# A change to a kernel

A Trainium2 kernel in raw Bass. Each change is traced through the code before it is run; then its result is given, and at the end why.

## The inputs

From the reference program:

~~~python
kernel_name = 'mk_rec_standalone_d1_rec_r8_c379e7'
_drawn_inputs = setup_inputs
def setup_inputs(seed: int=0):
    np.random.seed(seed)
    _w = jnp.asarray
    def _rec_inputs():
        import jax
        import jax.numpy as jnp
        _rk = jax.random.key(seed)
        r_x = -0.000292821 + 1.00034 * jax.random.normal(jax.random.fold_in(_rk, 1), (512, 64, 32), jnp.float32)
        return r_x
    r_x = _rec_inputs()
    def _L0_rec_setup():
        import jax, jax.numpy as jnp
        import numpy as np
        B, F, E = (256, 64, 32)
        H1, H2 = (64, 64)
        def _cin_layer(x0, hidden, W, b, n_fields, h_prev):
            Wr = W.reshape(W.shape[0], n_fields, h_prev)
            z = jnp.einsum('ofh,bef,beh->boe', Wr, x0, hidden) + b[:, None]
            return jax.nn.relu(z)
        key = jax.random.key(seed)
        k_x, k_w1, k_b1, k_w2, k_b2 = jax.random.split(key, 5)
        x = jax.random.normal(k_x, (B, F, E), dtype=jnp.float32)
        lim1 = float(np.sqrt(6.0 / (F * F + 2 * H1)))
        W1 = jax.random.uniform(k_w1, (2 * H1, F * F), jnp.float32, -lim1, lim1)
        b1 = jnp.zeros((2 * H1,), jnp.float32)
        lim2 = float(np.sqrt(6.0 / (F * H1 + H2)))
        W2 = jax.random.uniform(k_w2, (H2, F * H1), jnp.float32, -lim2, lim2)
        b2 = jnp.zeros((H2,), jnp.float32)
        return {'x': x, 'W1': W1, 'b1': b1, 'W2': W2, 'b2': b2}
    _L0_rec_all = _L0_rec_setup()
    _L0_rec_in = {k: v for k, v in _L0_rec_all.items() if k in ('W1', 'b1', 'W2', 'b2')}
    del _L0_rec_all
    return {'r_x': r_x, 'L0_rec_W1': _L0_rec_in['W1'], 'L0_rec_b1': _L0_rec_in['b1'], 'L0_rec_W2': _L0_rec_in['W2'], 'L0_rec_b2': _L0_rec_in['b2']}
def setup_inputs(seed=0):
    import zlib
    import numpy as np
    out = dict(_drawn_inputs(seed))
    spreads = {'L0_rec_b1': (0.0, 0.1), 'L0_rec_b2': (0.0, 0.1)}
    factors = {}
    for name, (base, spread) in spreads.items():
        noise = np.random.default_rng([zlib.crc32(name.encode()), seed]).standard_normal(out[name].shape)
        drawn = base * np.exp(spread * noise) if base else spread * noise
        out[name] = jnp.asarray(drawn.astype(out[name].dtype))
    for name, factor in factors.items():
        out[name] = (out[name] * factor).astype(out[name].dtype)
    return out
~~~

## The kernel

This version passes the check below.

~~~python
import concourse.bass as bass
from concourse import mybir
from contextlib import ExitStack
F = 64
O1, O2 = 128, 64
E = 32
W = 512
BT = W // E
NT = 8
NC1, NC2 = 2, 4
K1 = NC1 * NT
SLOTS = 3
NS = 6
PAIR = 2
X_RING, H_RING, L_RING = 3, 6, 6
G = 4
KW = NS * PAIR
HG = NT // G
NB = (NC2 - 1) * HG
NP = HG
RING = 3
STEP = 1 + NB
PE_1 = [("h", 0), ("h", 1), ("l", 0), ("w", 0), ("l", 1), ("h", 2), ("l", 2), ("h", 3), ("l", 3), ("h", 4),
        ("h", 5), ("l", 4), ("l", 5), ("far", 0)]
PE_FIRST = [("h", 0), ("h", 1), ("l", 0), ("l", 1), ("h", 2), ("h", 3), ("l", 2), ("l", 3), ("h", 4), ("h", 5),
            ("l", 4), ("w", 0), ("l", 5), ("far", 0)]
PE_2 = [("b", 0), ("b", 1), ("p", 0), ("b", 2), ("b", 3), ("p", 1), ("b", 4), ("b", 5)]
DVE_ORDER = [("x", 3), ("w", 0), ("x", 4), ("b", 0), ("join", 0), ("x", 5), ("b", 1), ("b", 2), ("sums", 0),
             ("next x", 0), ("next far", 0), ("b", 3), ("next x", 1), ("b", 4), ("next x", 2), ("b", 5)]
ACT_ORDER = [("h", 3), ("h", 4), ("take z2", 0), ("h", 5), ("next v", 0), ("relu z2", 0), ("take z1", 0), ("next h", 0), ("next far", 0),
             ("load v", 0), ("turn", 1), ("next h", 1), ("turn", 2), ("next h", 2), ("turn", 3)]
X_FIRST = 3
W1_PARTS = [(0, 2), (2, 6), (6, KW), (KW, K1 + 1)]
R_PARTS = [(0, 2), (2, 4), (4, NT)]
def build(nc, turned, dup, w1, w1_swapped, w2, parity, b1, b2, out_direct, out_second):
    f32 = mybir.dt.float32
    f32r = mybir.dt.float32r
    ALU = mybir.AluOpType
    ACT = mybir.ActivationFunctionType
    AX = mybir.AxisListType
    tiles = turned.shape[0]
    LOOPS = (tiles - 2) // SLOTS
    assert 1 + SLOTS * LOOPS == tiles - 1
    assert SLOTS * STEP % RING == 0 and SLOTS * NS % X_RING == 0 and NS % H_RING == 0 and NS % L_RING == 0
    ctx = ExitStack()
    with ctx:
        def sb(name, shape, dtype=f32):
            return ctx.enter_context(nc.sbuf_tensor(name, shape, dtype))
        def pb(name, shape):
            return ctx.enter_context(nc.psum_tensor(name, shape, f32))
        def sem(name):
            return ctx.enter_context(nc.semaphore(name))
        R = sb("R", [128, SLOTS, NT, W])
        V = sb("V", [128, NC1, W])
        w1_hi = sb("w1_hi", [128, KW, O1], f32r)
        w1_lo = sb("w1_lo", [128, KW, O1], f32r)
        w1_whole = sb("w1_whole", [128, K1 + 1 - KW, O1])
        w1_far_hi = sb("w1_far_hi", [64, O1], f32r)
        w1_far_r = sb("w1_far_r", [64, O1])
        w1_far = sb("w1_far", [64, O1], f32r)
        w2_sb = sb("w2_sb", [128, NC2 * NT, O2])
        parity_sb = sb("parity_sb", [128, 2])
        b1_sb = sb("b1_sb", [O1, 1])
        b2_sb = sb("b2_sb", [2 * O2, 1])
        x1 = sb("x1", [128, X_RING, PAIR, W])
        x1_hi = sb("x1_hi", [128, H_RING, PAIR, W], f32r)
        x1_lo = sb("x1_lo", [128, L_RING, PAIR, W], f32r)
        z = sb("z", [128, RING, G, W])
        zp = sb("zp", [128, NP, G, W])
        far = sb("far", [64, W])
        far_hi = sb("far_hi", [64, W], f32r)
        far_lo = sb("far_lo", [64, W], f32r)
        hid = sb("hid", [128, W])
        Hd = sb("Hd", [128, SLOTS, W])
        low_half = sb("low_half", [128, W])
        joined = sb("joined", [128, W])
        rows = sb("rows", [128, W])
        sums = sb("sums", [128, tiles + 1, BT])
        Vp = pb("Vp", [128, NC1, W])
        Hp = pb("Hp", [128, NC2 - 1, W])
        acc1 = pb("acc1", [O1, W])
        acc2 = pb("acc2", [2 * O2, W])
        z_flat = z[:].rearrange("p r g w -> p (r g w)")
        w1_raw = z_flat[:, 0:(K1 + 1) * O1].rearrange("p (k o) -> p k o", o=O1)
        w1_other = z_flat[:, (K1 + 1) * O1:2 * (K1 + 1) * O1].rearrange("p (k o) -> p k o", o=O1)
        b1_loaded = sem("b1_loaded")
        w1_loaded = [sem(f"w1_loaded{i}") for i in range(len(W1_PARTS))]
        w2_loaded = sem("w2_loaded")
        w1_summed = sem("w1_summed")
        w1_rounded = sem("w1_rounded")
        w1_ready = sem("w1_ready")
        r_loaded = [sem(f"r_loaded{s}") for s in range(SLOTS)]
        first_loaded = [sem(f"first_loaded{i}") for i in range(len(R_PARTS) - 1)] + [r_loaded[0]]
        v_loaded = sem("v_loaded")
        v_ready = sem("v_ready")
        h_ready = sem("h_ready")
        hid_ready = sem("hid_ready")
        hd_loaded = sem("hd_loaded")
        direct_ready = sem("direct_ready")
        low_half_ready = sem("low_half_ready")
        joined_ready = sem("joined_ready")
        second_ready = sem("second_ready")
        rows_summed = sem("rows_summed")
        far_made = sem("far_made")
        far_hi_made = sem("far_hi_made")
        far_lo_made = sem("far_lo_made")
        w1_far_ready = sem("w1_far_ready")
        z_made = sem("z_made")
        z_used = sem("z_used")
        x_made = sem("x_made")
        hi_made = sem("hi_made")
        hi_used = sem("hi_used")
        lo_made = sem("lo_made")
        lo_used = sem("lo_used")
        zp_made = sem("zp_made")
        zp_used = sem("zp_used")
        z1_done = sem("z1_done")
        stored = sem("stored")
        block = ctx.enter_context(nc.Block())
        def times(n, k, count, more=0):
            return n * (SLOTS * count) + (k * count + more)
        def tile(n, k):
            return times(n, k, 1)
        def is_first(n, k):
            return isinstance(n, int) and (n, k) == (0, 0)
        def is_last(n, k):
            return isinstance(n, int) and tile(n, k) == tiles - 1
        def rounds(n, k):
            return n + k // SLOTS + 1
        def w_group(n, k):
            return 0 if is_first(n, k) else times(n, k, STEP, 1 - STEP)
        def b_group(n, k, b):
            return times(n, k, STEP, (1 if is_last(n, k) else 2) + b)
        def buffer(group, k, *more):
            return group(0, k, *more) % RING
        def exists(n, k):
            return not isinstance(n, int) or tile(n, k) < tiles
        def steps(engine, step, loops=LOOPS):
            step(0, 0)
            with engine.Fori(0, loops) as n:
                for k in range(1, 1 + SLOTS):
                    step(n, k)
            for n in range(loops, LOOPS):
                for k in range(1, 1 + SLOTS):
                    step(n, k)
        @block.sync
        def _(sp):
            def load(n, k):
                s = k % SLOTS
                sp.dma_start(R[:, s, :, :],
                             bass.AP(tensor=turned.tensor, offset=times(n, k, 156 * W),
                                     ap=[[W, 128], [4 * W, NT], [1, W]])).then_inc(r_loaded[s], 16)
            def reload(n, k):
                sp.wait_ge(z_used, b_group(n, k - SLOTS, NB))
                load(n, k)
            def load_w1(part):
                first, end = W1_PARTS[part]
                for raw, source in ((w1_raw, w1), (w1_other, w1_swapped)):
                    sp.dma_start(raw[:, first:end, :], source[:, first:end, :]).then_inc(w1_loaded[part], 16)
            def load_first(part):
                t, end = R_PARTS[part]
                sp.dma_start(R[:, 0, t:end, :],
                             bass.AP(tensor=turned.tensor, offset=4 * t * W,
                                     ap=[[W, 128], [4 * W, end - t], [1, W]])).then_inc(first_loaded[part], 16)
            sp.dma_start(parity_sb[:], parity).then_inc(w1_loaded[0], 16)
            load_w1(0)
            load_first(0)
            load_first(1)
            load_w1(1)
            load_first(2)
            load_w1(2)
            load_w1(3)
            sp.dma_start(b1_sb[:], b1).then_inc(b1_loaded, 16)
            sp.wait_ge(hi_made, 3)
            load(0, 1)
            sp.dma_start(w2_sb[:], w2).then_inc(w2_loaded, 16)
            sp.dma_start(b2_sb[:], b2).then_inc(w2_loaded, 16)
            load(0, 2)
            loads = (tiles - SLOTS) // SLOTS
            with sp.Fori(1, 1 + loads) as n:
                for k in range(SLOTS):
                    reload(n, k)
            for k in range((tiles - SLOTS) % SLOTS):
                reload(1 + loads, k)
            sp.wait_ge(rows_summed, tiles)
            sp.dma_start(out_direct, sums[0:64, 0:tiles, :]).then_inc(stored, 16)
            sp.wait_ge(rows_summed, tiles + 1)
            sp.dma_start(out_second, sums[64:128, 1:tiles + 1, :]).then_inc(stored, 16)
            sp.wait_ge(stored, 32)
        @block.scalar
        def _(act):
            def load_v(n, k):
                if not is_first(n, k):
                    act.wait_ge(v_ready, tile(n, k))
                    act.wait_ge(far_made, tile(n, k))
                act.dma_start(V[:], bass.AP(tensor=dup.tensor, offset=times(n, k, 160 * W),
                                            ap=[[W, 128], [32 * W, NC1], [1, W]])).then_inc(v_loaded, 16)
            def copy_v(n, k):
                act.wait_ge(v_loaded, times(n, k + 1, 16))
                if not is_first(n, k):
                    act.wait_ge(x_made, times(n, k, NS))
                    act.wait_ge(z_made, 1 if isinstance(n, int) and k == 1 else times(n, k - 1, STEP, 2 - STEP))
                nc.scalar.activation(Vp[:], V[:], ACT.Copy).then_inc(v_ready, 1)
            def turn_h(n, k, c):
                if c == 1:
                    act.wait_ge(hd_loaded, times(n, k + 1, 32))
                if not is_first(n, k):
                    act.wait_ge(z_made, b_group(n, k - 1, c * HG))
                size = 64 if c == 2 else 32
                for q in range(0, 128, size):
                    to = (q + 32 * c) % 128
                    last = nc.scalar.activation(Hp[to:to + size, c - 1, :], Hd[q:q + size, k % SLOTS, :], ACT.Copy)
                last.then_inc(h_ready, 1)
            def high_part(n, k, s):
                act.wait_ge(x_made, times(n, k, NS, s + 1))
                if not is_first(n, k):
                    act.wait_ge(hi_used, times(n, k, NS, s + 1 - H_RING))
                nc.scalar.activation(x1_hi[:, s % H_RING, :, :], x1[:, (k * NS + s) % X_RING, :, :],
                                     ACT.Copy).then_inc(hi_made, 1)
            def take_z1(n, k):
                act.wait_ge(z1_done, tile(n, k + 1))
                if not is_first(n, k):
                    act.wait_ge(hd_loaded, times(n, k, 32))
                nc.scalar.activation(hid[64:128, :], acc1[64:128, :], ACT.Relu,
                                     bias=b1_sb[64:128, :]).then_inc(hid_ready, 1)
                if not is_first(n, k):
                    act.wait_ge(rows_summed, tile(n, k))
                nc.scalar.activation(rows[0:64, :], acc1[0:64, :], ACT.Relu,
                                     bias=b1_sb[0:64, :]).then_inc(direct_ready, 1)
                act.wait_ge(hid_ready, tile(n, k + 1))
                for r in range(2):
                    act.dma_start(Hd[r::2, k % SLOTS, :], hid[64:128, :]).then_inc(hd_loaded, 16)
            def far_high_part(n, k):
                act.wait_ge(far_made, tile(n, k + 1))
                if not is_first(n, k):
                    act.wait_ge(z1_done, tile(n, k))
                nc.scalar.activation(far_hi[:], far[:], ACT.Copy).then_inc(far_hi_made, 1)
            def take_z2(n, k):
                act.wait_ge(z_used, b_group(n, k, NB))
                nc.scalar.activation(low_half[64:128, :], acc2[0:64, :], ACT.Copy).then_inc(low_half_ready, 1)
            def relu_z2(n, k):
                act.wait_ge(joined_ready, tile(n, k + 1))
                act.wait_ge(rows_summed, tile(n, k + 1))
                nc.scalar.activation(rows[64:128, :], joined[64:128, :], ACT.Relu,
                                     bias=b2_sb[64:128, :]).then_inc(second_ready, 1)
            def step(n, k):
                for what, number in ACT_ORDER:
                    if what == "h" and not is_first(n, k):
                        high_part(n, k + 1, number)
                    if what == "next h" and exists(n, k + 2):
                        high_part(n, k + 2, number)
                    if what == "next v" and exists(n, k + 2):
                        copy_v(n, k + 2)
                    if what == "take z1":
                        take_z1(n, k + 1)
                    if what == "load v" and exists(n, k + 3):
                        load_v(n, k + 3)
                    if what == "next far" and exists(n, k + 2):
                        far_high_part(n, k + 2)
                    if what == "take z2" and not is_first(n, k):
                        take_z2(n, k - 1)
                    if what == "relu z2" and not is_first(n, k):
                        relu_z2(n, k - 1)
                    if what == "turn":
                        turn_h(n, k + 1, number)
            def round_w1(part):
                act.wait_ge(w1_summed, part + 1)
                if part == len(W1_PARTS) - 1:
                    nc.scalar.activation(w1_far_hi[:], w1_whole[0:64, K1 - KW, :], ACT.Copy).then_inc(w1_rounded, 1)
                else:
                    some = slice(*W1_PARTS[part])
                    nc.scalar.activation(w1_hi[:, some, :], w1_raw[:, some, :], ACT.Copy).then_inc(w1_rounded, 1)
            load_v(0, 0)
            copy_v(0, 0)
            round_w1(0)
            high_part(0, 0, 0)
            high_part(0, 0, 1)
            load_v(0, 1)
            round_w1(1)
            high_part(0, 0, 2)
            high_part(0, 0, 3)
            round_w1(2)
            high_part(0, 0, 4)
            round_w1(3)
            high_part(0, 0, 5)
            far_high_part(0, 0)
            act.wait_ge(b1_loaded, 16)
            copy_v(0, 1)
            for s in range(X_FIRST):
                high_part(0, 1, s)
            take_z1(0, 0)
            high_part(0, 1, 3)
            far_high_part(0, 1)
            turn_h(0, 0, 1)
            load_v(0, 2)
            high_part(0, 1, 4)
            turn_h(0, 0, 2)
            high_part(0, 1, 5)
            turn_h(0, 0, 3)
            act.wait_ge(w2_loaded, 32)
            steps(act, step, LOOPS - 1)
            n, k = LOOPS, 1
            take_z2(n, k - 1)
            relu_z2(n, k - 1)
            take_z2(n, k)
            relu_z2(n, k)
        @block.vector
        def _(dve):
            def v_copy(c, count):
                return Vp[:, NC1 - 1 - c, :].unsqueeze(1).to_broadcast([128, count, W])
            def split_products(n, k, s):
                if s == 0:
                    dve.wait_ge(v_ready, tile(n, k + 1))
                if is_first(n, k) and s * PAIR in (0, 2, 4):
                    dve.wait_ge(first_loaded[s], 16)
                elif not is_first(n, k) and s == 0:
                    dve.wait_ge(r_loaded[k % SLOTS], 16 * rounds(n, k))
                if not is_first(n, k) or s >= X_RING:
                    dve.wait_ge(lo_made, times(n, k, NS, s + 1 - X_RING))
                c, t = divmod(s * PAIR, NT)
                nc.vector.tensor_tensor(x1[:, (k * NS + s) % X_RING, :, :], v_copy(c, PAIR),
                                        R[:, k % SLOTS, t:t + PAIR, :], ALU.mult).then_inc(x_made, 1)
            def whole_products(n, k):
                if not is_first(n, k):
                    free = w_group(n, k) - RING + 1
                    if not isinstance(n, int) or free > 0:
                        dve.wait_ge(z_used, free)
                c, t = divmod(KW, NT)
                nc.vector.tensor_tensor(z[:, buffer(w_group, k), :, :], v_copy(c, G),
                                        R[:, k % SLOTS, t:t + G, :], ALU.mult).then_inc(z_made, 1)
            def layer2_products(n, k, b):
                c, half = divmod(b, HG)
                if half == 0:
                    dve.wait_ge(h_ready, times(n, k, NC2 - 1, c + 1))
                if not is_first(n, k) or b_group(n, k, b) >= RING:
                    dve.wait_ge(z_used, b_group(n, k, b) - RING + 1)
                nc.vector.tensor_tensor(z[:, (b_group(0, k, b) - (1 if is_last(n, k) else 0)) % RING, :, :],
                                        Hp[:, c, :].unsqueeze(1).to_broadcast([128, G, W]),
                                        R[:, k % SLOTS, half * G:(half + 1) * G, :], ALU.mult).then_inc(z_made, 1)
            def far_products(n, k):
                if not is_first(n, k):
                    dve.wait_ge(far_lo_made, tile(n, k))
                nc.vector.tensor_tensor(far[:], Vp[0:64, NC1 - 1, :], V[64:128, NC1 - 1, :],
                                        ALU.mult).then_inc(far_made, 1)
            def join_z2(n, k):
                dve.wait_ge(low_half_ready, tile(n, k + 1))
                if not is_first(n, k):
                    dve.wait_ge(second_ready, tile(n, k))
                nc.vector.tensor_tensor(joined[64:128, :], acc2[64:128, :], low_half[64:128, :],
                                        ALU.add).then_inc(joined_ready, 1)
            def sum_rows(n, k, part):
                nc.vector.tensor_reduce(sums[part, bass.ds(tile(n, k), 1), :].rearrange("p o b -> p (o b)"),
                                        rows[part, :].rearrange("p (b e) -> p b e", e=E),
                                        AX.X, ALU.add).then_inc(rows_summed, 1)
            def step(n, k):
                for what, number in DVE_ORDER:
                    if what == "x" and not is_last(n, k):
                        split_products(n, k + 1, number)
                    if what == "next x" and exists(n, k + 2):
                        split_products(n, k + 2, number)
                    if what == "w" and not is_last(n, k):
                        whole_products(n, k + 1)
                    if what == "b":
                        layer2_products(n, k, number)
                    if what == "next far" and exists(n, k + 2):
                        far_products(n, k + 2)
                    if what == "join" and not is_first(n, k):
                        join_z2(n, k - 1)
                    if what == "sums":
                        dve.wait_ge(direct_ready, tile(n, k + 1))
                        if not is_first(n, k):
                            dve.wait_ge(second_ready, tile(n, k))
                        sum_rows(n, k, slice(0, 64 if is_first(n, k) else 128))
            def sum_w1(part):
                first, end = W1_PARTS[part]
                dve.wait_ge(w1_loaded[part], 48 if part == 0 else 32)
                if part == 0:
                    nc.vector.scalar_tensor_tensor(out=w1_raw[:, 0, :], in0=w1_other[:, 0, :],
                                                   scalar=parity_sb[:, 0:1], in1=w1_raw[:, 0, :],
                                                   op0=ALU.mult, op1=ALU.add)
                    first = 1
                to = w1_whole[:] if part == len(W1_PARTS) - 1 else w1_raw[:, first:end, :]
                nc.vector.tensor_tensor(to, w1_raw[:, first:end, :], w1_other[:, first:end, :],
                                        ALU.add).then_inc(w1_summed, 1)
            def low_w1(part):
                dve.wait_ge(w1_rounded, part + 1)
                dve.wait_ge(w1_summed, part + 1)
                some = slice(*W1_PARTS[part])
                nc.vector.tensor_tensor(w1_lo[:, some, :], w1_raw[:, some, :], w1_hi[:, some, :].bitcast(f32),
                                        ALU.subtract).then_inc(w1_ready, 1)
            sum_w1(0)
            split_products(0, 0, 0)
            low_w1(0)
            split_products(0, 0, 1)
            far_products(0, 0)
            sum_w1(1)
            low_w1(1)
            split_products(0, 0, 2)
            split_products(0, 0, 3)
            sum_w1(2)
            low_w1(2)
            split_products(0, 0, 4)
            sum_w1(3)
            dve.wait_ge(w1_summed, 4)
            dve.wait_ge(w1_ready, 3)
            split_products(0, 0, 5)
            whole_products(0, 0)
            nc.vector.tensor_scalar(w1_far_r[:], w1_whole[0:64, K1 - KW, :], parity_sb[0:64, 0:1], None,
                                    ALU.mult).then_inc(w1_far_ready, 1)
            dve.wait_ge(w1_rounded, len(W1_PARTS))
            dve.wait_ge(w1_far_ready, 1)
            nc.vector.scalar_tensor_tensor(out=w1_far[:], in0=w1_far_hi[:].bitcast(f32), scalar=parity_sb[0:64, 1:2],
                                           in1=w1_far_r[:], op0=ALU.mult, op1=ALU.add).then_inc(w1_far_ready, 1)
            for s in range(X_FIRST):
                split_products(0, 1, s)
            far_products(0, 1)
            steps(dve, step, LOOPS - 1)
            step(LOOPS, 1)
            join_z2(LOOPS, 1)
            dve.wait_ge(second_ready, tiles)
            sum_rows(LOOPS, 2, slice(64, 128))
        @block.gpsimd
        def _(pool):
            def far_low_part(n, k):
                pool.wait_ge(far_hi_made, tile(n, k + 1))
                nc.gpsimd.tensor_tensor(far_lo[:], far[:], far_hi[:].bitcast(f32), ALU.subtract).then_inc(far_lo_made, 1)
            def low_part(n, k, s):
                pool.wait_ge(hi_made, times(n, k, NS, s + 1))
                if not is_first(n, k):
                    pool.wait_ge(lo_used, times(n, k, NS, s + 1 - L_RING))
                nc.gpsimd.tensor_tensor(x1_lo[:, s % L_RING, :, :], x1[:, (k * NS + s) % X_RING, :, :],
                                        x1_hi[:, s % H_RING, :, :].bitcast(f32), ALU.subtract).then_inc(lo_made, 1)
            def layer2(n, k):
                s = k % SLOTS
                pool.wait_ge(r_loaded[s], 16 * rounds(n, k))
                pool.wait_ge(hd_loaded, times(n, k + 1, 32))
                for g in range(NP):
                    if not is_first(n, k):
                        pool.wait_ge(zp_used, times(n, k - 1, NP, g + 1))
                    nc.gpsimd.tensor_tensor(
                        zp[:, g, :, :], Hd[:, s, :].unsqueeze(1).to_broadcast([128, G, W]),
                        R[:, s, g * G:(g + 1) * G, :], ALU.mult).then_inc(zp_made, 1)
            def layer1(n, k):
                for s in range(NS):
                    low_part(n, k, s)
                far_low_part(n, k)
            def step(n, k):
                layer1(n, k + 1)
                layer2(n, k)
            layer1(0, 0)
            steps(pool, step)
            layer2(LOOPS, 1)
        @block.tensor
        def _(pe):
            def layer1(n, k):
                if not is_first(n, k):
                    pe.wait_ge(direct_ready, tile(n, k))
                order = PE_FIRST if is_first(n, k) else PE_1
                for at, (what, number) in enumerate(order):
                    first, final = at == 0, at == len(order) - 1
                    if what == "h":
                        if is_first(n, k):
                            pe.wait_ge(w1_ready, [number * PAIR < end for _, end in W1_PARTS].index(True) + 1)
                        pe.wait_ge(hi_made, times(n, k, NS, number + 1))
                        for g in range(PAIR):
                            for w1_part in (w1_hi, w1_lo):
                                last = nc.tensor.matmul(acc1[:], w1_part[:, number * PAIR + g, :],
                                                        x1_hi[:, number % H_RING, g, :],
                                                        start=first and g == 0 and w1_part is w1_hi, stop=False)
                        last.then_inc(hi_used, 1)
                    if what == "l":
                        pe.wait_ge(lo_made, times(n, k, NS, number + 1))
                        for g in range(PAIR):
                            last = nc.tensor.matmul(acc1[:], w1_hi[:, number * PAIR + g, :],
                                                    x1_lo[:, number % L_RING, g, :],
                                                    start=False, stop=final and g == PAIR - 1)
                        last.then_inc(lo_used, 1)
                    if what == "w":
                        if is_first(n, k):
                            pe.wait_ge(w1_summed, len(W1_PARTS))
                        pe.wait_ge(z_made, 1 if is_first(n, k) else times(n, k, STEP, 2 - STEP))
                        for g in range(G):
                            last = nc.tensor.matmul(acc1[:], w1_whole[:, g, :], z[:, buffer(w_group, k), g, :],
                                                    start=False, stop=False)
                        last.then_inc(z_used, 1)
                    if what == "far":
                        pe.wait_ge(far_lo_made, tile(n, k + 1))
                        if is_first(n, k):
                            pe.wait_ge(w1_far_ready, 2)
                        nc.tensor.matmul(acc1[:], w1_far[:], far_hi[:], start=False, stop=False)
                        nc.tensor.matmul(acc1[:], w1_far[:], far_lo[:], start=False, stop=final).then_inc(z1_done, 1)
            def contract2(kt, g, products, first, final):
                half = g % 2
                return nc.tensor.matmul(acc2[half * O2:(half + 1) * O2, :], w2_sb[:, kt + g, :], products[:, g, :],
                                        start=first and g < 2, stop=final and g >= G - 2)
            def layer2(n, k):
                if not is_first(n, k):
                    pe.wait_ge(joined_ready, tile(n, k))
                for at, (what, number) in enumerate(PE_2):
                    first, final = at == 0, at == len(PE_2) - 1
                    if what == "b":
                        pe.wait_ge(z_made, b_group(n, k, number + 1))
                        for g in range(G):
                            last = contract2(NT + number * G, g,
                                             z[:, (b_group(0, k, number) - (1 if is_last(n, k) else 0)) % RING, :, :],
                                             first, final)
                        last.then_inc(z_used, 1)
                    if what == "p":
                        pe.wait_ge(zp_made, times(n, k, NP, number + 1))
                        for g in range(G):
                            last = contract2(number * G, g, zp[:, number, :, :], False, False)
                        last.then_inc(zp_used, 1)
            def step(n, k):
                layer1(n, k + 1)
                layer2(n, k)
            layer1(0, 0)
            pe.wait_ge(w2_loaded, 32)
            steps(pe, step)
            layer2(LOOPS, 1)
def kernel(r_x, L0_rec_W1, L0_rec_b1, L0_rec_W2, L0_rec_b2):
    import numpy as np
    import concourse.bacc as bacc
    from concourse import mybir
    from concourse.bass_utils import run_bass_kernel_spmd as run
    x = np.asarray(r_x)
    tiles = x.shape[0] // BT
    xt = x.reshape(tiles, BT, F, E).transpose(0, 2, 1, 3).reshape(tiles, F, W)
    row = np.arange(128 + 4 * (NT - 1))
    turned = np.ascontiguousarray(xt[:, (row // 2 + row % 2) % F, :])
    dup = np.ascontiguousarray(xt[:, ((np.arange(160) - 32) // 2) % F, :])
    i, r = np.arange(128) // 2, np.arange(128) % 2
    t = np.arange(NT)
    f = (i[:, None] + 2 * t[None, :] + r[:, None]) % F
    h = (i[:, None] - 16 * np.arange(NC2)[None, :]) % F
    ff = np.broadcast_to(f[:, None, :], (128, NC2, NT)).reshape(128, NC2 * NT)
    hh = np.broadcast_to(h[:, :, None], (128, NC2, NT)).reshape(128, NC2 * NT)
    w2 = np.asarray(L0_rec_W2).reshape(O2, F, F)
    w2 = np.ascontiguousarray(w2[:, ff, hh].transpose(1, 2, 0))
    near = i % 32
    f1 = np.concatenate([ff[:, :NC1 * NT], near[:, None]], axis=1)
    h1 = np.concatenate([hh[:, :NC1 * NT], near[:, None] + 32], axis=1)
    w1 = np.asarray(L0_rec_W1).reshape(O1, F, F)
    w1a = np.ascontiguousarray(w1[:, f1, h1].transpose(1, 2, 0))
    w1b = np.ascontiguousarray(w1[:, h1, f1].transpose(1, 2, 0))
    arrays = {
        "turned": turned, "dup": dup, "w1": w1a, "w1_swapped": w1b, "w2": w2,
        "parity": np.stack([r, 1 - 2 * r], axis=1).astype(np.float32),
        "b1": np.asarray(L0_rec_b1).reshape(O1, 1).copy(),
        "b2": np.tile(np.asarray(L0_rec_b2).reshape(O2, 1), (2, 1)),
    }
    nc = bacc.Bacc("TRN2", target_bir_lowering=False, num_devices=1)
    f32 = mybir.dt.float32
    args = [nc.dram_tensor(name, a.shape, f32, kind="ExternalInput").ap() for name, a in arrays.items()]
    out_direct = nc.dram_tensor("out_direct", (O2, tiles, BT), f32, kind="ExternalOutput").ap()
    out_second = nc.dram_tensor("out_second", (O2, tiles, BT), f32, kind="ExternalOutput").ap()
    build(nc, *args, out_direct, out_second)
    result = run(nc, [arrays], core_ids=[0]).results[0]
    direct = result["out_direct"].reshape(O2, tiles * BT)
    second = result["out_second"].reshape(O2, tiles * BT)
    return np.ascontiguousarray(np.concatenate([direct, second], axis=0).T)
~~~

## The check

Each version is built for the chip and then run in the instruction-level simulator with its race detector on. The run must end, and the outputs must be finite and agree with the reference within bounds. A version can fail by a data race, a semaphore race, a deadlock, NaN or inf, wrong values, a read of memory that it has not written, or a refusal by the build. The simulator fills memory that was never written with NaN and refuses most reads of bytes that still belong to an earlier tile.

## Change 1, to the kernel above

~~~diff
--- before.py
+++ after.py
@@ -10,24 +10,26 @@
 NC1, NC2 = 2, 4
 K1 = NC1 * NT
 SLOTS = 3
-NS = 6
+NS = 7
 PAIR = 2
 X_RING, H_RING, L_RING = 3, 6, 6
+KW = NS * PAIR
+GW = K1 - KW
 G = 4
-KW = NS * PAIR
 HG = NT // G
 NB = (NC2 - 1) * HG
 NP = HG
 RING = 3
 STEP = 1 + NB
 PE_1 = [("h", 0), ("h", 1), ("l", 0), ("w", 0), ("l", 1), ("h", 2), ("l", 2), ("h", 3), ("l", 3), ("h", 4),
-        ("h", 5), ("l", 4), ("l", 5), ("far", 0)]
+        ("l", 4), ("h", 5), ("l", 5), ("h", 6), ("l", 6), ("far", 0)]
 PE_FIRST = [("h", 0), ("h", 1), ("l", 0), ("l", 1), ("h", 2), ("h", 3), ("l", 2), ("l", 3), ("h", 4), ("h", 5),
-            ("l", 4), ("w", 0), ("l", 5), ("far", 0)]
+            ("l", 4), ("w", 0), ("l", 5), ("h", 6), ("l", 6), ("far", 0)]
 PE_2 = [("b", 0), ("b", 1), ("p", 0), ("b", 2), ("b", 3), ("p", 1), ("b", 4), ("b", 5)]
-DVE_ORDER = [("x", 3), ("w", 0), ("x", 4), ("b", 0), ("join", 0), ("x", 5), ("b", 1), ("b", 2), ("sums", 0),
-             ("next x", 0), ("next far", 0), ("b", 3), ("next x", 1), ("b", 4), ("next x", 2), ("b", 5)]
-ACT_ORDER = [("h", 3), ("h", 4), ("take z2", 0), ("h", 5), ("next v", 0), ("relu z2", 0), ("take z1", 0), ("next h", 0), ("next far", 0),
+DVE_ORDER = [("x", 3), ("w", 0), ("x", 4), ("b", 0), ("join", 0), ("x", 5), ("b", 1), ("x", 6), ("b", 2),
+             ("sums", 0), ("next x", 0), ("next far", 0), ("b", 3), ("next x", 1), ("next far low", 0),
+             ("b", 4), ("next x", 2), ("b", 5)]
+ACT_ORDER = [("h", 3), ("h", 4), ("take z2", 0), ("h", 5), ("h", 6), ("next v", 0), ("relu z2", 0), ("take z1", 0), ("next h", 0), ("next far", 0),
              ("load v", 0), ("turn", 1), ("next h", 1), ("turn", 2), ("next h", 2), ("turn", 3)]
 X_FIRST = 3
 W1_PARTS = [(0, 2), (2, 6), (6, KW), (KW, K1 + 1)]
@@ -41,7 +43,7 @@
     tiles = turned.shape[0]
     LOOPS = (tiles - 2) // SLOTS
     assert 1 + SLOTS * LOOPS == tiles - 1
-    assert SLOTS * STEP % RING == 0 and SLOTS * NS % X_RING == 0 and NS % H_RING == 0 and NS % L_RING == 0
+    assert SLOTS * STEP % RING == 0 and SLOTS * NS % X_RING == 0
     ctx = ExitStack()
     with ctx:
         def sb(name, shape, dtype=f32):
@@ -67,7 +69,6 @@
         x1_lo = sb("x1_lo", [128, L_RING, PAIR, W], f32r)
         z = sb("z", [128, RING, G, W])
         zp = sb("zp", [128, NP, G, W])
-        far = sb("far", [64, W])
         far_hi = sb("far_hi", [64, W], f32r)
         far_lo = sb("far_lo", [64, W], f32r)
         hid = sb("hid", [128, W])
@@ -78,6 +79,7 @@
         sums = sb("sums", [128, tiles + 1, BT])
         Vp = pb("Vp", [128, NC1, W])
         Hp = pb("Hp", [128, NC2 - 1, W])
+        far = pb("far", [64, W])
         acc1 = pb("acc1", [O1, W])
         acc2 = pb("acc2", [2 * O2, W])
         z_flat = z[:].rearrange("p r g w -> p (r g w)")
@@ -133,6 +135,9 @@
             return times(n, k, STEP, (1 if is_last(n, k) else 2) + b)
         def buffer(group, k, *more):
             return group(0, k, *more) % RING
+        def freed(n, k, s, ring):
+            before = s - ring if s >= ring else s + (NS - 1 - s) // ring * ring - NS
+            return times(n, k, NS, before + 1)
         def exists(n, k):
             return not isinstance(n, int) or tile(n, k) < tiles
         def steps(engine, step, loops=LOOPS):
@@ -213,8 +218,8 @@
                 last.then_inc(h_ready, 1)
             def high_part(n, k, s):
                 act.wait_ge(x_made, times(n, k, NS, s + 1))
-                if not is_first(n, k):
-                    act.wait_ge(hi_used, times(n, k, NS, s + 1 - H_RING))
+                if not is_first(n, k) or s >= H_RING:
+                    act.wait_ge(hi_used, freed(n, k, s, H_RING))
                 nc.scalar.activation(x1_hi[:, s % H_RING, :, :], x1[:, (k * NS + s) % X_RING, :, :],
                                      ACT.Copy).then_inc(hi_made, 1)
             def take_z1(n, k):
@@ -283,6 +288,7 @@
             high_part(0, 0, 4)
             round_w1(3)
             high_part(0, 0, 5)
+            high_part(0, 0, 6)
             far_high_part(0, 0)
             act.wait_ge(b1_loaded, 16)
             copy_v(0, 1)
@@ -296,6 +302,7 @@
             high_part(0, 1, 4)
             turn_h(0, 0, 2)
             high_part(0, 1, 5)
+            high_part(0, 1, 6)
             turn_h(0, 0, 3)
             act.wait_ge(w2_loaded, 32)
             steps(act, step, LOOPS - 1)
@@ -326,8 +333,8 @@
                     if not isinstance(n, int) or free > 0:
                         dve.wait_ge(z_used, free)
                 c, t = divmod(KW, NT)
-                nc.vector.tensor_tensor(z[:, buffer(w_group, k), :, :], v_copy(c, G),
-                                        R[:, k % SLOTS, t:t + G, :], ALU.mult).then_inc(z_made, 1)
+                nc.vector.tensor_tensor(z[:, buffer(w_group, k), 0:GW, :], v_copy(c, GW),
+                                        R[:, k % SLOTS, t:t + GW, :], ALU.mult).then_inc(z_made, 1)
             def layer2_products(n, k, b):
                 c, half = divmod(b, HG)
                 if half == 0:
@@ -342,6 +349,9 @@
                     dve.wait_ge(far_lo_made, tile(n, k))
                 nc.vector.tensor_tensor(far[:], Vp[0:64, NC1 - 1, :], V[64:128, NC1 - 1, :],
                                         ALU.mult).then_inc(far_made, 1)
+            def far_low_part(n, k):
+                dve.wait_ge(far_hi_made, tile(n, k + 1))
+                nc.vector.tensor_tensor(far_lo[:], far[:], far_hi[:].bitcast(f32), ALU.subtract).then_inc(far_lo_made, 1)
             def join_z2(n, k):
                 dve.wait_ge(low_half_ready, tile(n, k + 1))
                 if not is_first(n, k):
@@ -355,7 +365,8 @@
             def step(n, k):
                 for what, number in DVE_ORDER:
                     if what == "x" and not is_last(n, k):
-                        split_products(n, k + 1, number)
+                        if not (is_first(n, k) and number == X_FIRST):
+                            split_products(n, k + 1, number)
                     if what == "next x" and exists(n, k + 2):
                         split_products(n, k + 2, number)
                     if what == "w" and not is_last(n, k):
@@ -364,6 +375,8 @@
                         layer2_products(n, k, number)
                     if what == "next far" and exists(n, k + 2):
                         far_products(n, k + 2)
+                    if what == "next far low" and exists(n, k + 2):
+                        far_low_part(n, k + 2)
                     if what == "join" and not is_first(n, k):
                         join_z2(n, k - 1)
                     if what == "sums":
@@ -404,6 +417,7 @@
             dve.wait_ge(w1_summed, 4)
             dve.wait_ge(w1_ready, 3)
             split_products(0, 0, 5)
+            split_products(0, 0, 6)
             whole_products(0, 0)
             nc.vector.tensor_scalar(w1_far_r[:], w1_whole[0:64, K1 - KW, :], parity_sb[0:64, 0:1], None,
                                     ALU.mult).then_inc(w1_far_ready, 1)
@@ -411,9 +425,13 @@
             dve.wait_ge(w1_far_ready, 1)
             nc.vector.scalar_tensor_tensor(out=w1_far[:], in0=w1_far_hi[:].bitcast(f32), scalar=parity_sb[0:64, 1:2],
                                            in1=w1_far_r[:], op0=ALU.mult, op1=ALU.add).then_inc(w1_far_ready, 1)
-            for s in range(X_FIRST):
+            split_products(0, 1, 0)
+            far_low_part(0, 0)
+            for s in range(1, X_FIRST):
                 split_products(0, 1, s)
             far_products(0, 1)
+            split_products(0, 1, X_FIRST)
+            far_low_part(0, 1)
             steps(dve, step, LOOPS - 1)
             step(LOOPS, 1)
             join_z2(LOOPS, 1)
@@ -421,13 +439,10 @@
             sum_rows(LOOPS, 2, slice(64, 128))
         @block.gpsimd
         def _(pool):
-            def far_low_part(n, k):
-                pool.wait_ge(far_hi_made, tile(n, k + 1))
-                nc.gpsimd.tensor_tensor(far_lo[:], far[:], far_hi[:].bitcast(f32), ALU.subtract).then_inc(far_lo_made, 1)
             def low_part(n, k, s):
                 pool.wait_ge(hi_made, times(n, k, NS, s + 1))
-                if not is_first(n, k):
-                    pool.wait_ge(lo_used, times(n, k, NS, s + 1 - L_RING))
+                if not is_first(n, k) or s >= L_RING:
+                    pool.wait_ge(lo_used, freed(n, k, s, L_RING))
                 nc.gpsimd.tensor_tensor(x1_lo[:, s % L_RING, :, :], x1[:, (k * NS + s) % X_RING, :, :],
                                         x1_hi[:, s % H_RING, :, :].bitcast(f32), ALU.subtract).then_inc(lo_made, 1)
             def layer2(n, k):
@@ -443,7 +458,6 @@
             def layer1(n, k):
                 for s in range(NS):
                     low_part(n, k, s)
-                far_low_part(n, k)
             def step(n, k):
                 layer1(n, k + 1)
                 layer2(n, k)
@@ -479,7 +493,7 @@
                         if is_first(n, k):
                             pe.wait_ge(w1_summed, len(W1_PARTS))
                         pe.wait_ge(z_made, 1 if is_first(n, k) else times(n, k, STEP, 2 - STEP))
-                        for g in range(G):
+                        for g in range(GW):
                             last = nc.tensor.matmul(acc1[:], w1_whole[:, g, :], z[:, buffer(w_group, k), g, :],
                                                     start=False, stop=False)
                         last.then_inc(z_used, 1)
~~~

### Trace

1. The diff, in order.
   - `NS` 6→7, so `KW` = 14 and `GW` = 2. `STEP` stays 7. `PE_1`, `PE_FIRST`, `DVE_ORDER` and `ACT_ORDER` gain part 6, and `DVE_ORDER` gains "next far low".
   - The assert no longer requires `NS % H_RING == 0` and `NS % L_RING == 0`.
   - `far` moves from SBUF to PSUM.
   - `freed` gives the wait values for the hi and lo rings, and is used in `high_part` and `low_part`.
   - Prologue calls for part 6 are added on ACT and DVE.
   - `whole_products` and the PE "w" loop cover `GW` groups.
   - `far_low_part` moves from Pool to DVE. Split part 3 of tile 1 moves from the first step into the prologue.

2. Constants. There are 512/16 = 32 tiles and `LOOPS` = 10, and 1+30 = 31 holds. 3·7 % 3 = 0 holds for both remaining assertions. The x1 slot is (7k+s) % 3, and each loop trip adds 21, so global part index modulo 3 is kept. `W1_PARTS` becomes (0,2),(2,6),(6,14),(14,17). `w1_whole` has 3 columns; the far column is K1-KW = 2, and PE uses 0 and 1. Part 6 covers K indices 12 and 13, giving c=1, t=4..5. The whole part has divmod(14,8) = (1,6), giving t=6..7. All 16 are covered once. For h 6 on the first tile, 12 < 14 picks part 2 and `w1_ready` 3, which is right.

3. Space. SBUF gains 2 KiB in `w1_hi` and `w1_lo` together and loses 1 KiB in `w1_whole` and 2 KiB in `far`, so it shrinks. PSUM holds Vp 2 banks, Hp 3, far 1, acc1 1 and acc2 1, exactly 8.

4. Is `far` legal in PSUM? `far_products` writes fp32 from VectorE with one PSUM input (Vp) and one SBUF input (V). `far_low_part` reads PSUM `far` and SBUF `far_hi`. The Trainium skill's PSUM page allows one PSUM tensor input on VectorE and none on GpSimd; Pool no longer reads it. ACT reads it after `far_made`, DVE reads it after `far_hi_made`, and the next write waits for `far_lo_made`. The bank is never shared at one time. `far_hi` is rewritten after `z1_done`, which implies that `far_lo` was made and PE finished. `far_lo` is rewritten after `far_hi_made`, hence also after that `z1_done`. Closed.

5. Is there a cycle in the prologue? DVE makes x indices 0..6, whole, then index 7, and then waits `far_hi_made` 1. ACT reaches that after `high_part(0, 0, 6)`, whose x exists. ACT needs `hi_used` 1 there, given by the first h. DVE then makes index 8, 9, far(0,1) and index 10. Index 10 needs `lo_made` 8, i.e. Pool's part 0 of tile 1, which needs `lo_used` 7; PE supplies that without `far_lo`. Then `far_low_part(0, 1)` waits for ACT's far, which sits behind `take_z1(0, 0)` and `high_part(0, 1, 3)`. Both are supplied, the latter by the moved index 10. The cycle does not form.

6. A middle trip. DVE waits in "next far low" for `far_hi` of tile k+2. ACT reaches it after `take_z1` of k+1 and "next h" 0; x part 0 of k+2 is already issued, and PE's layer 1 of k+1 has its `far_lo` from the step before. x 6 stands before b 2, and b 1 needs only `z_used` 7k+1, the previous tile's b 5. At the last step the `exists` and `is_last` guards skip the right parts. No cycle appears.

7. `freed` by hand for ring 6. For s=6, before = 0, the same tile's part 0. For s=0, before = 0+6-7 = -1, so the wait is 7·tile, the previous tile's part 6. For s=1..5, before = s-7, the previous tile's same part. PE takes h parts and l parts each in ascending order, so `hi_used` and `lo_used` count the right matmuls. For `x1_lo` PE is the only reader, so that ring closes.

8. `x1_hi` has a second reader: Pool's `low_part` reads `x1_hi[:, s % H_RING, :, :]`. Does anything order that read before ACT's rewrite? ACT waits for `hi_used`, which speaks of PE, and `x_made`. The x part with global index j waits for `lo_made` j-2, so ACT's high part j knows only that low parts through j-3 have finished. For reuse distances 6 and 7 that suffices. For s=0 after s=6 the distance is 1, and it does not.

9. First tile to second, slot 0. Pool `low_part(0, 0, 6)` waits `hi_made` ≥ 7 and `lo_used` ≥ 1, then reads slot 6 % 6 = 0 and increments `lo_made` to 7. ACT `high_part(0, 1, 0)` waits `x_made` ≥ 8 and `hi_used` ≥ 7, then writes slot 0.
   - `x_made` 8 comes from DVE index 7, behind `lo_made` ≥ 5, and it is issued before `far_low_part(0, 0)`.
   - `hi_used` 7 comes from ("h", 6) in `PE_FIRST`, which follows ("l", 5), behind `lo_made` ≥ 6. ("l", 6), the wait for 7, comes after it.
   - ACT's waits in between are `far_made` 1, `b1_loaded`, `v_loaded` 32, `x_made` 7 and `z_made` 1. None comes after low part 6.
   Nothing carries `lo_made` 7 to ACT before the write. `take_z1(0, 0)`, whose `z1_done` would carry it, stands after `for s in range(X_FIRST): high_part(0, 1, s)`.

10. Is it only a formal gap? After low part 5, PE needs two matmuls for l 5 and four for h 6, about 1.3 µs at 216 ns each. Pool starts low part 6 at the same point, on 1024 fp32 elements per partition. At the roughly 2.6 cycles per element that the Trainium skill's GPSIMD page gives for two inputs, that is about 2.2 µs. The ACT write can therefore land inside the read.

11. Steady trips. "next h" 0 of tile k+2 stands after `take_z1` of k+1, which waits `z1_done` for that tile. PE has then passed ("l", 6) and its `lo_made` wait. The s=0 rewrite is ordered there, so the gap exists once, at tile 1.

12. Other sharing. `whole_products(0, 0)` overwrites `w1_raw` after `w1_summed` 4 and `w1_ready` 3, the latter implying ACT's rounding reads. x1 rewrites wait for the low part three back, which implies its high part. These hold.

13. Forecast: the build should accept the kernel and no deadlock is found. ACT's write of `x1_hi` slot 0 for tile 1 and Pool's read of the same slot for part 6 of tile 0 are unordered, whatever the schedule. Wrong low parts would be a later effect of that. A data race is expected first.

Verdict before the run: it fails with a data race (chance of passing: 4 in 100).

### Result

The version failed with a data race.

~~~text
RaceCondition: Single-core race (core 0)
WRITE(x1_hi) without proper synchronization with prior op READ(x1_hi) which is Pool instruction #12, but this WRITE is only synchronized with Pool instructions through #11.
Prior Instruction I-1192 :  PL TensorTensor wait:S[lo_used]>=1 out=[dt.float32r@x1_lo_set:[[6144, 128], [1, 1024]]] in=[dt.float32@x1_set:[[3072, 128], [1, 1024]], dt.float32@x1_hi_set:[[6144, 128], [1, 1024]]] op=AluOpType.subtract  update:S[lo_made]++1
[cut]
~~~

## Trying a fix

Step 9 found this fault. The Pool read waiting `lo_used` >= 1 matches `low_part(0, 0, 6)`, where `freed` gives 1; the `x1_hi` WRITE is likely ACT's `high_part(0, 1, 0)`. Pool #12 is the read; #11 bounds the WRITE's synchronization. The message is cut. ACT lacks `lo_made` 7.

~~~diff
--- before.py
+++ after.py
@@ -293,4 +293,5 @@
             act.wait_ge(b1_loaded, 16)
             copy_v(0, 1)
+            act.wait_ge(lo_made, NS)
             for s in range(X_FIRST):
                 high_part(0, 1, s)
~~~

With `NS` = 7, ACT waits until Pool's last low part of tile 0 has finished before it rewrites slot 0. That part needs only `hi_made` 7, which ACT has already supplied, and `lo_used` 1 from PE, so no cycle forms. Later increments of `lo_made` follow the counted ones on Pool. Later tiles remain ordered through `z1_done`. The patch takes no space; the main risk is another fault hidden behind this race. Chance of passing: 88 in 100.

The patched version passed the check.

The printed message does not show the line of the WRITE, but only `high_part` writes `x1_hi`, and `high_part(0, 1, 0)` is its first write to slot 0 after part 6 of tile 0. The pass bears out step 9 and shows no second fault in the simulator; the patched version was not run on a chip. The patch cures the race with the one order that was missing. It gives up the unsafe overlap of `high_part(0, 1, 0)` with `low_part(0, 0, 6)` and undoes no part of the change. A `lo_made` wait on `freed(n, k, s, H_RING)` inside `high_part`, under the same guard as its `hi_used` wait, is another place to mend; it was not run.

## Why change 1 failed

The deciding rule comes from the code: `hi_used` counts PE's use of a slot of `x1_hi`, so by itself it does not show that Pool has read the slot; something that shows Pool's read finished, such as a wait on `lo_made`, direct or through a chain of waits, has to carry that. In the earlier kernel `NS` = 6 and `H_RING` = 6 gave every slot a reuse distance of 6, which the order already carried by `x_made` covered.

A run on a chip could go wrong too. The Trainium skill's architecture page calls unsynchronised access to the same memory by independent engines a real hazard. The wrong low part itself is not run.

The trace in hindsight. The forecast was right. Steps 8 and 9 decided it: the reuse distance, then the `lo_made` counts that reach ACT. One sentence of step 8 is too strong: it says that high part j knows only of low parts through j-3, but `hi_used` also carries the `lo_made` waits that PE has passed, so the first high part of tile 1 knows of low part 5 of tile 0, as step 9 shows. The verdict does not change. Step 10's durations are estimates from matmul and Pool add rates and are not run; the race does not need them. The pass of the patched version, which keeps the PSUM `far`, the shorter whole products and the prologue order with one wait added, supports steps 4, 5, 11 and 12 in the simulator only.

To carry over. When the number of parts per tile stops being a multiple of the ring size, recompute the reuse distance of every slot across the tile boundary. Then check it against each reader of the slot, including one that is ordered only indirectly through another ring's wait.
